# A change to a kernel

A Trainium2 kernel in Tile for eight cores. Each change is traced through the code before it is run; then its result is given, and at the end why.

## The inputs

From the reference program:

~~~python
kernel_name = 'mk_seq_preln_d1_jaxref_r8_0c5eb3'
~~~

The reference program's inputs, by name, type and shape, before any split over the cores:

~~~text
L0_attn_x: bfloat16 [32, 256, 128]
L0_attn_Wq: bfloat16 [128, 128]
L0_attn_Wk: bfloat16 [128, 128]
L0_attn_Wv: bfloat16 [128, 128]
L0_attn_Wo: bfloat16 [128, 128]
L0_ffn_gate_kernel: bfloat16 [128, 16]
L0_ffn_gate_bias: bfloat16 [16]
L0_ffn_w_gate: bfloat16 [16, 128, 64]
L0_ffn_w_up: bfloat16 [16, 128, 64]
L0_ffn_w_down: bfloat16 [16, 64, 128]
L0_ffn_sw_gate: bfloat16 [128, 128]
L0_ffn_sw_up: bfloat16 [128, 128]
L0_ffn_sw_down: bfloat16 [128, 128]
~~~

## The kernel

This version passes the check below.

~~~python
import ml_dtypes
import numpy as np
import concourse.bass as bass
import concourse.tile as tile
from concourse import mybir
from concourse.libnrt import PhysicalAddress, get_dma_mask_from_physical, logical_to_physical_core_id
from concourse.kernels.custom_comms.operand import DstId, remote_transfer
BF = mybir.dt.bfloat16
FH = mybir.dt.float16
F32 = mybir.dt.float32
ALU = mybir.AluOpType
ACTF = mybir.ActivationFunctionType
AX = mybir.AxisListType
DVE_HEADS = 5
ENG = mybir.EngineType
CORES = ("core_a", "core_b", "hbm")
def input_shard_spec():
    return {"L0_attn_x": (CORES, None, None)}
def _tables():
    ident = np.eye(128, dtype=np.float32)
    p = np.arange(128)[:, None] % 64
    up = (np.arange(128)[:, None] >= 64)
    i = np.arange(64)[None, :]
    own = (i >= p).astype(np.float32)
    nxt = (p > i).astype(np.float32)
    m0 = np.concatenate([np.where(up, nxt, own), np.where(up, own, nxt)], 1)
    m1 = np.concatenate([np.where(up, 0.0, own), np.where(up, own, nxt)], 1)
    heads = (((np.arange(128)[:, None] // 8) % 4) == np.arange(4)[None, :]).astype(np.float32)
    tie = np.broadcast_to(np.arange(16) * -1.2e-7, (128, 16)).astype(np.float32)
    return (np.concatenate([ident, m0, m1], 1).astype(ml_dtypes.bfloat16), ident.astype(np.float16),
            np.concatenate([heads, tie], 1).astype(np.float32))
def kernel(tc, ins, outs):
    nc = tc.nc
    out = outs[0]
    x = ins["L0_attn_x"]
    tb_b, tb_h, tb_f = _tables()
    table_b = nc.inline_tensor(tb_b, "table_b")
    table_h = nc.inline_tensor(tb_h, "table_h")
    table_f = nc.inline_tensor(tb_f, "table_f")
    comb_dram = nc.dram_tensor("comb_dram", [2, 16, 512], BF)
    from contextlib import ExitStack
    with ExitStack() as es:
        const = es.enter_context(tc.sbuf_pool(name="const", bufs=1))
        work = es.enter_context(tc.sbuf_pool(name="work", bufs=2))
        big = es.enter_context(tc.psum_pool(name="big", bufs=2))
        acc = es.enter_context(tc.psum_pool(name="acc", bufs=2))
        tr = es.enter_context(tc.psum_pool(name="tr", bufs=2))
        nc.scalar.preload_act_table_set("natural_log_exp_and_others")
        xs = const.tile([128, 8, 128], BF, name="xs")
        xv = x[:, :, :].rearrange("b (p k) c -> p b k c", k=2)
        xb = xs[:].rearrange("p (b k) c -> p b k c", k=2)
        wn = const.tile([128, 4, 128], BF, name="wn")
        cb_t = const.tile([128, 384], BF, name="cb_t")
        idh = const.tile([128, 128], FH, name="idh")
        cf = const.tile([128, 20], F32, name="cf")
        W = {nm: ins["L0_attn_W" + nm][:, :] for nm in "qkvo"}
        nc.sync.dma_start(out=xb[:, 0], in_=xv[:, 0])
        nc.scalar.dma_start(out=cb_t[:], in_=table_b[:, :])
        nc.gpsimd.dma_start(out=idh[:], in_=table_h[:, :])
        nc.sync.dma_start(out=wn[:, 0, :], in_=W["q"])
        nc.scalar.dma_start(out=wn[:, 1, :], in_=W["k"])
        nc.gpsimd.dma_start(out=xb[:, 2], in_=xv[:, 2])
        nc.sync.dma_start(out=xb[:, 1], in_=xv[:, 1])
        nc.scalar.dma_start(out=wn[:, 2, :], in_=W["v"])
        nc.gpsimd.dma_start(out=xb[:, 3], in_=xv[:, 3])
        nc.sync.dma_start(out=cf[:], in_=table_f[:, :])
        nc.sync.dma_start(out=wn[:, 3, :], in_=W["o"])
        gk = const.tile([128, 16], BF, name="gk")
        nc.sync.dma_start(out=gk[:], in_=ins["L0_ffn_gate_kernel"][:, :])
        gb = const.tile([128, 16], BF, name="gb")
        nc.sync.dma_start(out=gb[:], in_=ins["L0_ffn_gate_bias"][:].partition_broadcast(128))
        wg = const.tile([128, 9, 128], BF, name="wg")
        wu = const.tile([128, 9, 128], BF, name="wu")
        wd = const.tile([128, 9, 128], BF, name="wd")
        for w, a, bnm in ((wg, "w_gate", "sw_gate"), (wu, "w_up", "sw_up")):
            nc.sync.dma_start(out=w[:, 0:8, :].rearrange("p a (e m) -> p (a e) m", e=2),
                              in_=ins["L0_ffn_" + a][:, :, :].rearrange("e h m -> h e m"))
            nc.sync.dma_start(out=w[:, 8, :], in_=ins["L0_ffn_" + bnm][:, :])
        nc.sync.dma_start(out=wd[:, 0:8, :], in_=ins["L0_ffn_w_down"][:, :, :].flatten_outer_dims().rearrange("(a p) h -> p a h", p=128))
        nc.sync.dma_start(out=wd[:, 8, :], in_=ins["L0_ffn_sw_down"][:, :])
        idb = cb_t[:, 0:128]
        msk = cb_t[:, 128:384].rearrange("p (k f) -> p k f", k=2)
        vz = const.tile([128, 4, 2, 16, 9], FH, name="vz")
        vf = const.tile([128, 8, 16, 9], FH, name="vf")
        zero = const.tile([128, 512], BF, name="zero")
        bias = const.tile([128, 16], F32, name="bias")
        kc = const.tile([128, 4], F32, name="kc")
        nc.vector.memset(kc[:, 0:2], 1e-5)
        nc.vector.memset(kc[:, 2:4], -0.5)
        nc.vector.memset(vf[:, :, :, 8], 1.0)
        nc.vector.memset(zero[:], 0.0)
        nc.gpsimd.memset(vz[0:64, :, 1], 0.0)
        nc.gpsimd.memset(vz[64:128, :, 0], 0.0)
        xn = const.tile([128, 8, 128], FH, name="xn")
        xnT = const.tile([128, 1024], FH, name="xnT")
        kT = const.tile([128, 1024], FH, name="kT")
        qT = const.tile([128, 1024], FH, name="qT")
        qm = const.tile([128, 4, 1024], FH, name="qm")
        wt = const.tile([128, 4, 128], BF, name="wt")
        x1 = const.tile([128, 8, 128], F32, name="x1")
        xn2T = const.tile([128, 8, 128], FH, name="xn2T")
        lg = const.tile([128, 8, 16], F32, name="lg")
        mine = const.tile([128, 8, 128], BF, name="mine")
        every = [const.tile([128, 8, 512], BF, name="every%d" % k) for k in range(2)]
        scale = float(1.0 / np.sqrt(8.0))
        st_, mv_, rs_ = {}, {}, {}
        def ln_stats(key, src):
            st = work.tile([128, 2, 6], F32, name="st", bufs=3)
            mv = work.tile([128, 2, 2], F32, name="mv", bufs=3)
            for k in range(2):
                nc.vector.bn_stats(out=st[:, k, :], in_=src[:, k, :])
                nc.vector.bn_aggr(out=mv[:, k, :], in_=st[:, k, :])
            mv_[key] = mv
        def ln_rstd(key, pool=False):
            rs = work.tile([128, 2], F32, name="rs", bufs=3)
            mv = mv_[key]
            if pool:
                nc.gpsimd.tensor_tensor(out=rs[:], in0=mv[:, :, 1], in1=kc[:, 0:2], op=ALU.add)
                nc.gpsimd.tensor_tensor(out=rs[:], in0=rs[:], in1=kc[:, 2:4], op=ALU.pow)
            else:
                nc.scalar.activation(out=rs[:], in_=mv[:, :, 1], func=ACTF.Ln, bias=kc[:, 0:1])
                nc.scalar.activation(out=rs[:], in_=rs[:], func=ACTF.Exp, scale=-0.5)
            rs_[key] = rs
        def ln_apply(key, src, dst, eng):
            for k in range(2):
                eng.tensor_scalar(out=dst[:, k, :], in0=src[:, k, :], scalar1=mv_[key][:, k, 0:1], scalar2=rs_[key][:, k:k + 1],
                                  op0=ALU.subtract, op1=ALU.mult)
        def xsb(b):
            return xs[:, 2 * b:2 * b + 2, :]
        def prep0(b):
            ln_stats(("a", b), xsb(b))
        def prep1(b):
            ln_rstd(("a", b))
            ln_apply(("a", b), xsb(b), xn[:, 2 * b:2 * b + 2, :], nc.vector)
        def prep2(b):
            sl = slice(256 * b, 256 * b + 256)
            xp = tr.tile([128, 2, 128], FH, name="xp", tag="tr")
            for k in range(2):
                nc.tensor.transpose(xp[:, k, :], xn[:, 2 * b + k, :], idh[:])
            nc.vector.tensor_copy(out=xnT[:, sl].rearrange("c (p k) -> c p k", k=2), in_=xp[:].rearrange("c k p -> c p k"))
        def prep3(b):
            sl = slice(256 * b, 256 * b + 256)
            qk = acc.tile([128, 2, 256], F32, name="qk", tag="acc")
            for k in range(2):
                nc.tensor.matmul(qk[:, k, :], lhsT=wt[:, k, :], rhs=xnT[:, sl], start=True, stop=True)
            nc.scalar.copy(out=qT[:, sl], in_=qk[:, 0, :])
            if b < 1:
                nc.vector.tensor_copy(out=kT[:, sl], in_=qk[:, 1, :])
            else:
                nc.scalar.copy(out=kT[:, sl], in_=qk[:, 1, :])
            for j in range(4):
                eng = nc.vector
                eng.tensor_scalar(out=qm[:, j, sl], in0=qT[:, sl], scalar1=cf[:, j:j + 1], scalar2=None, op0=ALU.mult)
        def prep4(b):
            vp = tr.tile([128, 2, 16, 8], F32, name="vp", tag="tr")
            for k in range(2):
                t = 2 * b + k
                nc.tensor.matmul(vp[:, k].rearrange("p h d -> p (h d)"), lhsT=xnT[:, 128 * t:128 * t + 128], rhs=wt[:, 2, :], start=True, stop=True)
            nc.scalar.copy(out=vf[:, 2 * b:2 * b + 2, :, 0:8].rearrange("p t h d -> p (t h) d"), in_=vp[:].rearrange("p t h d -> p (t h) d"))
            nc.gpsimd.tensor_copy(out=vz[0:64, b, 0], in_=vf[0:64, 2 * b])
            nc.gpsimd.tensor_copy(out=vz[64:128, b, 1], in_=vf[64:128, 2 * b])
        o_, pt_, s_ = {}, {}, {}
        def score(u):
            t, rr = u // 2, u % 2
            hf = t % 2
            s = big.tile([128, 2, 4, 128], F32, name="s", tag="big")
            s_[u] = s
            for r2 in range(2):
                r = 2 * rr + r2
                rows = slice(32 * r, 32 * r + 32)
                nc.tensor.matmul(s[0:64, r2, :, :], lhsT=kT[rows, 128 * t:128 * t + 64],
                                 rhs=qm[rows, :, 128 * t:128 * t + 128], start=True, stop=True, tile_position=(32 * r, 0))
                lo = 128 * t + (128 if hf == 0 else 64)
                base = qm[rows, :, lo:lo + 64]
                rhs = bass.AP(base.tensor, base.offset, [base.ap[0], base.ap[1], [-64 if hf == 0 else 0, 2], base.ap[2]])
                nc.tensor.matmul(s[64:128, r2, :, :].rearrange("p j (k i) -> p j k i", k=2), lhsT=kT[rows, 128 * t + 64:128 * t + 128],
                                 rhs=rhs, start=True, stop=True, tile_position=(32 * r, 64))
        def prob(u):
            hf = (u // 2) % 2
            pt = work.tile([128, 8, 128], BF, name="pt", bufs=4)
            pt_[u] = pt
            nc.scalar.activation(out=pt[:], in_=s_[u][:].rearrange("p r j c -> p (r j) c"), func=ACTF.Exp, scale=scale)
            mk = msk[:, hf, :].unsqueeze(1)
            for eng, a, n in ((nc.vector, 0, DVE_HEADS), (nc.gpsimd, DVE_HEADS, 8 - DVE_HEADS)):
                if n:
                    eng.tensor_tensor(out=pt[:, a:a + n, :], in0=pt[:, a:a + n, :], in1=mk.to_broadcast([128, n, 128]), op=ALU.mult)
        def values(u):
            t, rr = u // 2, u % 2
            b, hf = t // 2, t % 2
            if u % 4 == 0:
                o = acc.tile([128, 2, 16, 9], F32, name="o", tag="acc")
                o_[b] = o
                nc.tensor.matmul(o[:].rearrange("p t h d -> p (t h d)"), lhsT=zero[:, 0:128], rhs=zero[:, 0:288], start=True, stop=False, skip_group_check=True)
            o, pt = o_[b], pt_[u]
            for k in range(8):
                h = 8 * rr + k
                if hf == 0:
                    nc.tensor.matmul(o[0:64, :, h, :], lhsT=pt[:, k, 0:64], rhs=vz[:, b, :, h, :], start=False, stop=False, skip_group_check=True)
                    nc.tensor.matmul(o[64:128, 0, h, :], lhsT=pt[:, k, 64:128], rhs=vf[:, t, h, :], start=False, stop=True, skip_group_check=True)
                else:
                    nc.tensor.matmul(o[:, 1, h, :], lhsT=pt[:, k, :], rhs=vf[:, t, h, :], start=False, stop=True, skip_group_check=True)
        hold = {}
        def post0(b):
            o = o_[b]
            rl = work.tile([128, 2, 16], F32, name="rl")
            nc.vector.reciprocal(out=rl[:], in_=o[:, :, :, 8])
            on = work.tile([128, 2, 16, 8], FH, name="on")
            nc.vector.tensor_tensor(out=on[:].rearrange("p t h d -> p (t h) d"), in0=o[:, :, :, 0:8].rearrange("p t h d -> p (t h) d"),
                                    in1=rl[:].rearrange("p t h -> p (t h)").unsqueeze(2).to_broadcast([128, 32, 8]), op=ALU.mult)
            hold["on", b] = on
        def post1(b):
            on = hold["on", b]
            op = tr.tile([128, 2, 128], FH, name="op", tag="tr")
            for k in range(2):
                nc.tensor.transpose(op[:, k, :], on[:, k].rearrange("p h d -> p (h d)"), idh[:])
            oT = work.tile([128, 2, 128], FH, name="oT")
            nc.scalar.copy(out=oT[:], in_=op[:])
            hold["oT", b] = oT
        def post2(b):
            ap = tr.tile([128, 2, 128], F32, name="ap", tag="tr")
            od = hold["oT", b][:].rearrange("c t p -> c (t p)").rearrange("c (p k) -> c k p", k=2)
            for k in range(2):
                nc.tensor.matmul(ap[:, k, :], lhsT=od[:, k, :], rhs=wt[:, 3, :], start=True, stop=True)
            xb1 = x1[:, 2 * b:2 * b + 2, :]
            nc.vector.tensor_tensor(out=xb1, in0=ap[:], in1=xsb(b), op=ALU.add)
            ln_stats(("f", b), xb1)
        def post3(b):
            ln_rstd(("f", b), pool=(b == 3))
            xn2 = work.tile([128, 2, 128], FH, name="xn2")
            ln_apply(("f", b), x1[:, 2 * b:2 * b + 2, :], xn2, nc.vector)
            hold["xn2", b] = xn2
        def post4(b):
            xn2 = hold["xn2", b]
            xp2 = tr.tile([128, 2, 128], FH, name="xp2", tag="tr")
            for k in range(2):
                nc.tensor.transpose(xp2[:, k, :], xn2[:, k, :], idh[:])
            nc.vector.tensor_copy(out=xn2T[:, 2 * b:2 * b + 2, :], in_=xp2[:])
        def post5(b):
            lp = tr.tile([128, 2, 16], F32, name="lp", tag="tr")
            for k in range(2):
                nc.tensor.matmul(lp[:, k, :], lhsT=xn2T[:, 2 * b + k, :], rhs=gk[:], start=True, stop=True)
            lb = lg[:, 2 * b:2 * b + 2, :]
            if b == 3:
                nc.scalar.activation(out=lb, in_=lp[:], func=ACTF.Tanh, scale=0.5)
                nc.vector.tensor_scalar(out=lb, in0=lb, scalar1=0.5, scalar2=0.5, op0=ALU.mult, op1=ALU.add)
            else:
                nc.scalar.activation(out=lb, in_=lp[:], func=ACTF.Exp, scale=-1.0)
                nc.vector.tensor_scalar(out=lb, in0=lb, scalar1=1.0, scalar2=None, op0=ALU.add)
                nc.vector.reciprocal(out=lb, in_=lb)
        cbs = {}
        def router(hb):
            T = 4
            e = lg[:, 4 * hb:4 * hb + 4, :]
            sc = work.tile([128, T, 16], F32, name="sc")
            nc.vector.tensor_tensor(out=sc[:], in0=e, in1=bias[:].unsqueeze(1).to_broadcast([128, T, 16]), op=ALU.add)
            s2 = sc[:].rearrange("p t (g k) -> p (t g) k", k=2)
            hi = work.tile([128, T * 8], F32, name="hi")
            ps = work.tile([128, T * 8], F32, name="ps")
            nc.vector.tensor_tensor(out=hi[:], in0=s2[:, :, 0], in1=s2[:, :, 1], op=ALU.max)
            nc.vector.tensor_tensor(out=ps[:], in0=s2[:, :, 0], in1=s2[:, :, 1], op=ALU.add)
            h2 = hi[:].rearrange("p (g k) -> p g k", k=2)
            p2 = ps[:].rearrange("p (g k) -> p g k", k=2)
            gs = work.tile([128, T * 4], F32, name="gs")
            nc.vector.tensor_tensor(out=gs[:], in0=h2[:, :, 0], in1=h2[:, :, 1], op=ALU.add)
            nc.vector.tensor_tensor(out=gs[:], in0=gs[:], in1=p2[:, :, 0], op=ALU.max)
            nc.vector.tensor_tensor(out=gs[:], in0=gs[:], in1=p2[:, :, 1], op=ALU.max)
            g2 = gs[:].rearrange("p (g k) -> p g k", k=2)
            gh = work.tile([128, T * 2], F32, name="gh")
            gl = work.tile([128, T * 2], F32, name="gl")
            nc.vector.tensor_tensor(out=gh[:], in0=g2[:, :, 0], in1=g2[:, :, 1], op=ALU.max)
            nc.vector.tensor_tensor(out=gl[:], in0=g2[:, :, 0], in1=g2[:, :, 1], op=ALU.min)
            gh2 = gh[:].rearrange("p (g k) -> p g k", k=2)
            gl2 = gl[:].rearrange("p (g k) -> p g k", k=2)
            ta = work.tile([128, T], F32, name="ta")
            tb = work.tile([128, T], F32, name="tb")
            nc.vector.tensor_tensor(out=ta[:], in0=gh2[:, :, 0], in1=gh2[:, :, 1], op=ALU.min)
            nc.vector.tensor_tensor(out=tb[:], in0=gl2[:, :, 0], in1=gl2[:, :, 1], op=ALU.max)
            nc.vector.tensor_tensor(out=ta[:], in0=ta[:], in1=tb[:], op=ALU.max)
            gm = work.tile([128, T, 4], F32, name="gm")
            nc.vector.tensor_tensor(out=gm[:], in0=gs[:].rearrange("p (t g) -> p t g", g=4),
                                    in1=ta[:].unsqueeze(2).to_broadcast([128, T, 4]), op=ALU.is_ge)
            mk = work.tile([128, T, 16], F32, name="mk")
            nc.vector.tensor_tensor(out=mk[:].rearrange("p t (g k) -> p (t g) k", k=4), in0=sc[:].rearrange("p t (g k) -> p (t g) k", k=4),
                                    in1=gm[:].rearrange("p t g -> p (t g)").unsqueeze(2).to_broadcast([128, T * 4, 4]), op=ALU.mult)
            t8 = work.tile([128, T, 8], F32, name="t8")
            for t in range(T):
                nc.vector.max(out=t8[:, t, :], in_=mk[:, t, :])
            sm = work.tile([128, T], F32, name="sm")
            nc.vector.tensor_reduce(out=sm[:], in_=t8[:, :, 0:4], axis=AX.X, op=ALU.add)
            nc.vector.tensor_scalar(out=sm[:], in0=sm[:], scalar1=1e-20, scalar2=None, op0=ALU.add)
            nc.vector.reciprocal(out=sm[:], in_=sm[:])
            ge = work.tile([128, T, 16], F32, name="ge")
            nc.vector.tensor_tensor(out=ge[:], in0=mk[:], in1=t8[:, :, 3:4].to_broadcast([128, T, 16]), op=ALU.is_ge)
            nc.vector.scalar_tensor_tensor(out=ge[:], in0=ge[:], scalar=2.5, in1=mk[:], op0=ALU.mult, op1=ALU.mult)
            cw = work.tile([128, 16, T], BF, name="cw")
            nc.vector.tensor_tensor(out=cw[:].rearrange("p e t -> p t e"), in0=ge[:], in1=sm[:].unsqueeze(2).to_broadcast([128, T, 16]), op=ALU.mult)
            cp = tr.tile([64, 128], BF, name="cp", tag="tr")
            nc.tensor.transpose(cp[:], cw[:].rearrange("p e t -> p (e t)"), idb)
            cT = work.tile([64, 128], BF, name="cT")
            nc.vector.tensor_copy(out=cT[:], in_=cp[:])
            nc.sync.dma_start(out=comb_dram[hb].rearrange("e (t p) -> (e t) p", p=128), in_=cT[:])
            cb = const.tile([128, 8, 512], BF, name="cb%d" % hb)
            v = comb_dram[hb].rearrange("(a e) n -> e a n", e=2)
            for s in range(2):
                nc.sync.dma_start(out=cb[64 * s:64 * s + 64, :, :], in_=v[s].unsqueeze(0).to_broadcast([64, 8, 512]))
            cbs[hb] = cb
        gu_, hh_, y_ = {}, {}, {}
        def gate_up(hb, a):
            rhs = xn2T[:, 4 * hb:4 * hb + 4, :].rearrange("p t c -> p (t c)")
            gu = big.tile([128, 2, 512], F32, name="gu", tag="big")
            nc.tensor.matmul(gu[:, 0, :], lhsT=wg[:, a, :], rhs=rhs, start=True, stop=True)
            nc.tensor.matmul(gu[:, 1, :], lhsT=wu[:, a, :], rhs=rhs, start=True, stop=True)
            gu_[hb, a] = gu
        def hidden(hb, a):
            gu = gu_[hb, a]
            sg = work.tile([128, 512], BF, name="sg", bufs=3)
            nc.scalar.activation(out=sg[:], in_=gu[:, 0, :], func=ACTF.Silu)
            hh = work.tile([128, 512], BF, name="hh", bufs=10)
            if a in (1, 3, 5):
                ub = work.tile([128, 512], BF, name="ub")
                nc.scalar.copy(out=ub[:], in_=gu[:, 1, :])
                nc.vector.tensor_tensor(out=hh[:], in0=ub[:], in1=sg[:], op=ALU.mult)
            else:
                nc.vector.tensor_tensor(out=hh[:], in0=gu[:, 1, :], in1=sg[:], op=ALU.mult)
            hh_[hb, a] = hh
        def combine(hb, a):
            hh = hh_[hb, a]
            if a < 8:
                eng = nc.gpsimd if a in (0, 2, 4) else nc.vector
                eng.tensor_tensor(out=hh[:], in0=hh[:], in1=cbs[hb][:, a, :], op=ALU.mult)
        def down(hb, a, first, last):
            if first:
                y = acc.tile([128, 4, 128], F32, name="y", tag="acc")
                y_[hb] = y
                nc.tensor.matmul(y[:].rearrange("p t c -> p (t c)"), lhsT=zero[:, 0:128], rhs=zero[:], start=True, stop=False, skip_group_check=True)
            y, hh = y_[hb], hh_[hb, a]
            for t in range(4):
                nc.tensor.matmul(y[:, t, :], lhsT=hh[:, 128 * t:128 * t + 128], rhs=wd[:, a, :], start=False, stop=last, skip_group_check=True)
            if last:
                nc.vector.tensor_tensor(out=mine[:, 4 * hb:4 * hb + 4, :], in0=y[:], in1=x1[:, 4 * hb:4 * hb + 4, :], op=ALU.add)
        cc = es.enter_context(tc.collective(replica_groups=[list(range(8))], shared_outs=[every[0][:], every[1][:]], sems=2))
        ov = out[:, :, :].rearrange("(r h b) (p k) c -> h p r b (k c)", r=8, h=2, k=2)
        def send(hb):
            src = mine[:, 4 * hb:4 * hb + 4, :]
            flat = src.rearrange("p t c -> p (t c)")
            for arm in tc.SwitchCoreId([ENG.Pool, ENG.SP]):
                rank = arm.logical % 8
                root = logical_to_physical_core_id(arm.logical - rank, arm.node_id_4, trn_type="TRN2")
                if rank:
                    pa = PhysicalAddress.from_phys(root)
                    cc.remote_dma_fused([remote_transfer(dst_ids=[DstId(rid=pa.rid, pnc=pa.pnc)],
                                                         dma_engine_mask=get_dma_mask_from_physical(arm.pa.phys, root),
                                                         remote_sem=cc.sems[hb].sem, src=flat, dst=every[hb][:, rank, :])])
                else:
                    cc.wait_entry_barrier(synchronizes=[])
                    inc = 0
                    for r in range(1, 8):
                        peer = logical_to_physical_core_id(arm.logical + r, arm.node_id_4, trn_type="TRN2")
                        inc += bin(get_dma_mask_from_physical(peer, arm.pa.phys)).count("1")
                    nc.sync.dma_start(out=ov[hb, :, 0], in_=src.rearrange("p (b k) c -> p b (k c)", k=2))
                    cc.wait_inc(cc.sems[hb], inc, acquire=[every[hb][:]])
                    for r in range(1, 8):
                        nc.sync.dma_start(out=ov[hb, :, r], in_=every[hb][:, r, :].rearrange("p (b f) -> p b f", b=2))
        with tc.manual_schedule(engines={ENG.PE, ENG.Activation}):
            wtp = tr.tile([128, 4, 128], BF, name="wtp", tag="tr")
            for k in range(3):
                nc.tensor.transpose(wtp[:, k, :], wn[:, k, :], idb)
            prep0(0)
            prep1(0)
            nc.scalar.copy(out=wt[:, 0:3, :], in_=wtp[:, 0:3, :])
            prep2(0)
            prep3(0)
            prep0(1)
            prep1(1)
            score(0)
            prep2(1)
            prep4(0)
            prob(0)
            score(1)
            prep3(1)
            prob(1)
            prep4(1)
            nc.tensor.transpose(wtp[:, 3, :], wn[:, 3, :], idb)
            nc.scalar.copy(out=wt[:, 3, :], in_=wtp[:, 3, :])
            nc.gpsimd.tensor_add(out=bias[:], in0=cf[:, 4:20], in1=gb[:])
            preps = [prep0, prep1, prep2, prep3, prep4]
            posts = [post0, post1, post2, post3, post4, post5]
            work_at = {}
            for b in (2, 3):
                for k, f in enumerate(preps):
                    work_at.setdefault(4 * (b - 2) + k - (k == 4), []).append((f, b))
            for b in range(4):
                for k, f in enumerate(posts):
                    work_at.setdefault(4 * b + 4 + k, []).append((f, b))
            order = (8, 1, 3, 5, 0, 2, 4, 6, 7)
            moe = [(hb, a) for hb in range(2) for a in order]
            LAG = 5
            gi = [0]
            def gate_next():
                if gi[0] < len(moe):
                    gate_up(*moe[gi[0]])
                    gi[0] += 1
            for u in range(16):
                if u > 1:
                    prob(u)
                if u + 2 < 16:
                    score(u + 2)
                else:
                    gate_next()
                if u > 0:
                    values(u - 1)
                for f, b in work_at.get(u, []):
                    f(b)
                if u == 14:
                    router(0)
            for i in range(len(moe) + LAG):
                if i == 0:
                    values(15)
                if i < len(moe):
                    hidden(*moe[i])
                    gate_next()
                for f, b in work_at.get(16 + i, []):
                    f(b)
                if i == 5:
                    router(1)
                if i >= LAG:
                    hb, a = moe[i - LAG]
                    combine(hb, a)
                    down(hb, a, a == order[0], a == order[-1])
                    if a == order[-1]:
                        send(hb)
~~~

## The check

Each version is built for the chip and then run in the instruction-level simulator with its race detector on. The run must end, and the outputs must be finite and agree with the reference within bounds. A version can fail by a data race, a semaphore race, a deadlock, NaN or inf, wrong values, a read of memory that it has not written, or a refusal by the build. The simulator fills memory that was never written with NaN and refuses most reads of bytes that still belong to an earlier tile. Tile gives a tile its slot at its first write; tiles of one tag take their slots in the order in which the code first writes them, while other ready work may be reordered; a deadlock over slots is found when the kernel is built. The race detector takes semaphore waits and drains, with what follows from them, as order. Queue order serves between TensorE's matmuls and transposes, except in the row-tile case below; on another engine it does not order a compute instruction's write after an earlier compute instruction's read, whatever the distance. It also counts as data races, when nothing orders them, two engines on one PSUM bank and 32-partition quadrant, reads included; two matmuls from different row tiles of one tiling mode into one bank and quadrant; and two Pool instructions in which different Q7 cores both read or both write the same 16 partitions, the cores being counted from each operand's start partition. A wait on an engine's compute instruction covers its earlier compute instructions. Most reads of SBUF or PSUM bytes last written under another tensor's name are refused, padding included.

## Change 1, to the kernel above

~~~diff
--- before.py
+++ after.py
@@ -127,38 +127,45 @@
                                   op0=ALU.subtract, op1=ALU.mult)
         def xsb(b):
             return xs[:, 2 * b:2 * b + 2, :]
-        def prep0(b):
+        hold = {}
+        def p_stats(b):
             ln_stats(("a", b), xsb(b))
-        def prep1(b):
+        def p_rstd(b):
             ln_rstd(("a", b))
+        def p_apply(b):
             ln_apply(("a", b), xsb(b), xn[:, 2 * b:2 * b + 2, :], nc.vector)
-        def prep2(b):
+        def p_tr(b):
+            xp = tr.tile([128, 2, 128], FH, name="xp", tag="tr")
+            for k in range(2):
+                nc.tensor.transpose(xp[:, k, :], xn[:, 2 * b + k, :], idh[:])
+            hold["xp", b] = xp
+        def p_xnT(b):
             sl = slice(256 * b, 256 * b + 256)
-            xp = tr.tile([128, 2, 128], FH, name="xp", tag="tr")
-            for k in range(2):
-                nc.tensor.transpose(xp[:, k, :], xn[:, 2 * b + k, :], idh[:])
-            nc.vector.tensor_copy(out=xnT[:, sl].rearrange("c (p k) -> c p k", k=2), in_=xp[:].rearrange("c k p -> c p k"))
-        def prep3(b):
+            nc.vector.tensor_copy(out=xnT[:, sl].rearrange("c (p k) -> c p k", k=2), in_=hold["xp", b][:].rearrange("c k p -> c p k"))
+        def p_qk(b):
             sl = slice(256 * b, 256 * b + 256)
             qk = acc.tile([128, 2, 256], F32, name="qk", tag="acc")
             for k in range(2):
                 nc.tensor.matmul(qk[:, k, :], lhsT=wt[:, k, :], rhs=xnT[:, sl], start=True, stop=True)
-            nc.scalar.copy(out=qT[:, sl], in_=qk[:, 0, :])
-            if b < 1:
-                nc.vector.tensor_copy(out=kT[:, sl], in_=qk[:, 1, :])
-            else:
-                nc.scalar.copy(out=kT[:, sl], in_=qk[:, 1, :])
-            for j in range(4):
-                eng = nc.vector
-                eng.tensor_scalar(out=qm[:, j, sl], in0=qT[:, sl], scalar1=cf[:, j:j + 1], scalar2=None, op0=ALU.mult)
-        def prep4(b):
+            hold["qk", b] = qk
+        def p_v(b):
             vp = tr.tile([128, 2, 16, 8], F32, name="vp", tag="tr")
             for k in range(2):
                 t = 2 * b + k
                 nc.tensor.matmul(vp[:, k].rearrange("p h d -> p (h d)"), lhsT=xnT[:, 128 * t:128 * t + 128], rhs=wt[:, 2, :], start=True, stop=True)
-            nc.scalar.copy(out=vf[:, 2 * b:2 * b + 2, :, 0:8].rearrange("p t h d -> p (t h) d"), in_=vp[:].rearrange("p t h d -> p (t h) d"))
+            hold["vp", b] = vp
+        def p_qT(b):
+            nc.scalar.copy(out=qT[:, 256 * b:256 * b + 256], in_=hold["qk", b][:, 0, :])
+        def p_kT(b, eng):
+            eng(out=kT[:, 256 * b:256 * b + 256], in_=hold["qk", b][:, 1, :])
+        def p_vf(b):
+            nc.scalar.copy(out=vf[:, 2 * b:2 * b + 2, :, 0:8].rearrange("p t h d -> p (t h) d"), in_=hold["vp", b][:].rearrange("p t h d -> p (t h) d"))
             nc.gpsimd.tensor_copy(out=vz[0:64, b, 0], in_=vf[0:64, 2 * b])
             nc.gpsimd.tensor_copy(out=vz[64:128, b, 1], in_=vf[64:128, 2 * b])
+        def p_qm(b):
+            sl = slice(256 * b, 256 * b + 256)
+            for j in range(4):
+                nc.vector.tensor_scalar(out=qm[:, j, sl], in0=qT[:, sl], scalar1=cf[:, j:j + 1], scalar2=None, op0=ALU.mult)
         o_, pt_, s_ = {}, {}, {}
         def score(u):
             t, rr = u // 2, u % 2
@@ -175,12 +182,13 @@
                 rhs = bass.AP(base.tensor, base.offset, [base.ap[0], base.ap[1], [-64 if hf == 0 else 0, 2], base.ap[2]])
                 nc.tensor.matmul(s[64:128, r2, :, :].rearrange("p j (k i) -> p j k i", k=2), lhsT=kT[rows, 128 * t + 64:128 * t + 128],
                                  rhs=rhs, start=True, stop=True, tile_position=(32 * r, 64))
-        def prob(u):
-            hf = (u // 2) % 2
+        def expo(u):
             pt = work.tile([128, 8, 128], BF, name="pt", bufs=4)
             pt_[u] = pt
             nc.scalar.activation(out=pt[:], in_=s_[u][:].rearrange("p r j c -> p (r j) c"), func=ACTF.Exp, scale=scale)
-            mk = msk[:, hf, :].unsqueeze(1)
+        def mask(u):
+            pt = pt_[u]
+            mk = msk[:, (u // 2) % 2, :].unsqueeze(1)
             for eng, a, n in ((nc.vector, 0, DVE_HEADS), (nc.gpsimd, DVE_HEADS, 8 - DVE_HEADS)):
                 if n:
                     eng.tensor_tensor(out=pt[:, a:a + n, :], in0=pt[:, a:a + n, :], in1=mk.to_broadcast([128, n, 128]), op=ALU.mult)
@@ -199,8 +207,7 @@
                     nc.tensor.matmul(o[64:128, 0, h, :], lhsT=pt[:, k, 64:128], rhs=vf[:, t, h, :], start=False, stop=True, skip_group_check=True)
                 else:
                     nc.tensor.matmul(o[:, 1, h, :], lhsT=pt[:, k, :], rhs=vf[:, t, h, :], start=False, stop=True, skip_group_check=True)
-        hold = {}
-        def post0(b):
+        def f_norm(b):
             o = o_[b]
             rl = work.tile([128, 2, 16], F32, name="rl")
             nc.vector.reciprocal(out=rl[:], in_=o[:, :, :, 8])
@@ -208,43 +215,55 @@
             nc.vector.tensor_tensor(out=on[:].rearrange("p t h d -> p (t h) d"), in0=o[:, :, :, 0:8].rearrange("p t h d -> p (t h) d"),
                                     in1=rl[:].rearrange("p t h -> p (t h)").unsqueeze(2).to_broadcast([128, 32, 8]), op=ALU.mult)
             hold["on", b] = on
-        def post1(b):
+        def f_otr(b):
             on = hold["on", b]
             op = tr.tile([128, 2, 128], FH, name="op", tag="tr")
             for k in range(2):
                 nc.tensor.transpose(op[:, k, :], on[:, k].rearrange("p h d -> p (h d)"), idh[:])
+            hold["op", b] = op
+        def f_oT(b):
             oT = work.tile([128, 2, 128], FH, name="oT")
-            nc.scalar.copy(out=oT[:], in_=op[:])
+            nc.scalar.copy(out=oT[:], in_=hold["op", b][:])
             hold["oT", b] = oT
-        def post2(b):
+        def f_wo(b):
             ap = tr.tile([128, 2, 128], F32, name="ap", tag="tr")
             od = hold["oT", b][:].rearrange("c t p -> c (t p)").rearrange("c (p k) -> c k p", k=2)
             for k in range(2):
                 nc.tensor.matmul(ap[:, k, :], lhsT=od[:, k, :], rhs=wt[:, 3, :], start=True, stop=True)
+            hold["ap", b] = ap
+        def f_x1(b):
             xb1 = x1[:, 2 * b:2 * b + 2, :]
-            nc.vector.tensor_tensor(out=xb1, in0=ap[:], in1=xsb(b), op=ALU.add)
+            nc.vector.tensor_tensor(out=xb1, in0=hold["ap", b][:], in1=xsb(b), op=ALU.add)
             ln_stats(("f", b), xb1)
-        def post3(b):
-            ln_rstd(("f", b), pool=(b == 3))
+        def f_rstd(b):
+            ln_rstd(("f", b), pool=(b >= 2))
+        def f_apply(b):
             xn2 = work.tile([128, 2, 128], FH, name="xn2")
             ln_apply(("f", b), x1[:, 2 * b:2 * b + 2, :], xn2, nc.vector)
             hold["xn2", b] = xn2
-        def post4(b):
-            xn2 = hold["xn2", b]
+        def f_tr(b):
             xp2 = tr.tile([128, 2, 128], FH, name="xp2", tag="tr")
             for k in range(2):
-                nc.tensor.transpose(xp2[:, k, :], xn2[:, k, :], idh[:])
-            nc.vector.tensor_copy(out=xn2T[:, 2 * b:2 * b + 2, :], in_=xp2[:])
-        def post5(b):
+                nc.tensor.transpose(xp2[:, k, :], hold["xn2", b][:, k, :], idh[:])
+            hold["xp2", b] = xp2
+        def f_xT(b):
+            nc.vector.tensor_copy(out=xn2T[:, 2 * b:2 * b + 2, :], in_=hold["xp2", b][:])
+        def f_lg(b):
             lp = tr.tile([128, 2, 16], F32, name="lp", tag="tr")
             for k in range(2):
                 nc.tensor.matmul(lp[:, k, :], lhsT=xn2T[:, 2 * b + k, :], rhs=gk[:], start=True, stop=True)
+            hold["lp", b] = lp
+        def f_sig(b):
             lb = lg[:, 2 * b:2 * b + 2, :]
-            if b == 3:
-                nc.scalar.activation(out=lb, in_=lp[:], func=ACTF.Tanh, scale=0.5)
+            if b >= 2:
+                nc.scalar.activation(out=lb, in_=hold["lp", b][:], func=ACTF.Tanh, scale=0.5)
+            else:
+                nc.scalar.activation(out=lb, in_=hold["lp", b][:], func=ACTF.Exp, scale=-1.0)
+        def f_sg2(b):
+            lb = lg[:, 2 * b:2 * b + 2, :]
+            if b >= 2:
                 nc.vector.tensor_scalar(out=lb, in0=lb, scalar1=0.5, scalar2=0.5, op0=ALU.mult, op1=ALU.add)
             else:
-                nc.scalar.activation(out=lb, in_=lp[:], func=ACTF.Exp, scale=-1.0)
                 nc.vector.tensor_scalar(out=lb, in0=lb, scalar1=1.0, scalar2=None, op0=ALU.add)
                 nc.vector.reciprocal(out=lb, in_=lb)
         cbs = {}
@@ -253,51 +272,72 @@
             e = lg[:, 4 * hb:4 * hb + 4, :]
             sc = work.tile([128, T, 16], F32, name="sc")
             nc.vector.tensor_tensor(out=sc[:], in0=e, in1=bias[:].unsqueeze(1).to_broadcast([128, T, 16]), op=ALU.add)
+            yield
             s2 = sc[:].rearrange("p t (g k) -> p (t g) k", k=2)
             hi = work.tile([128, T * 8], F32, name="hi")
             ps = work.tile([128, T * 8], F32, name="ps")
             nc.vector.tensor_tensor(out=hi[:], in0=s2[:, :, 0], in1=s2[:, :, 1], op=ALU.max)
+            yield
             nc.vector.tensor_tensor(out=ps[:], in0=s2[:, :, 0], in1=s2[:, :, 1], op=ALU.add)
+            yield
             h2 = hi[:].rearrange("p (g k) -> p g k", k=2)
             p2 = ps[:].rearrange("p (g k) -> p g k", k=2)
             gs = work.tile([128, T * 4], F32, name="gs")
             nc.vector.tensor_tensor(out=gs[:], in0=h2[:, :, 0], in1=h2[:, :, 1], op=ALU.add)
+            yield
             nc.vector.tensor_tensor(out=gs[:], in0=gs[:], in1=p2[:, :, 0], op=ALU.max)
+            yield
             nc.vector.tensor_tensor(out=gs[:], in0=gs[:], in1=p2[:, :, 1], op=ALU.max)
+            yield
             g2 = gs[:].rearrange("p (g k) -> p g k", k=2)
             gh = work.tile([128, T * 2], F32, name="gh")
             gl = work.tile([128, T * 2], F32, name="gl")
             nc.vector.tensor_tensor(out=gh[:], in0=g2[:, :, 0], in1=g2[:, :, 1], op=ALU.max)
+            yield
             nc.vector.tensor_tensor(out=gl[:], in0=g2[:, :, 0], in1=g2[:, :, 1], op=ALU.min)
+            yield
             gh2 = gh[:].rearrange("p (g k) -> p g k", k=2)
             gl2 = gl[:].rearrange("p (g k) -> p g k", k=2)
             ta = work.tile([128, T], F32, name="ta")
             tb = work.tile([128, T], F32, name="tb")
             nc.vector.tensor_tensor(out=ta[:], in0=gh2[:, :, 0], in1=gh2[:, :, 1], op=ALU.min)
+            yield
             nc.vector.tensor_tensor(out=tb[:], in0=gl2[:, :, 0], in1=gl2[:, :, 1], op=ALU.max)
+            yield
             nc.vector.tensor_tensor(out=ta[:], in0=ta[:], in1=tb[:], op=ALU.max)
+            yield
             gm = work.tile([128, T, 4], F32, name="gm")
             nc.vector.tensor_tensor(out=gm[:], in0=gs[:].rearrange("p (t g) -> p t g", g=4),
                                     in1=ta[:].unsqueeze(2).to_broadcast([128, T, 4]), op=ALU.is_ge)
+            yield
             mk = work.tile([128, T, 16], F32, name="mk")
             nc.vector.tensor_tensor(out=mk[:].rearrange("p t (g k) -> p (t g) k", k=4), in0=sc[:].rearrange("p t (g k) -> p (t g) k", k=4),
                                     in1=gm[:].rearrange("p t g -> p (t g)").unsqueeze(2).to_broadcast([128, T * 4, 4]), op=ALU.mult)
+            yield
             t8 = work.tile([128, T, 8], F32, name="t8")
             for t in range(T):
                 nc.vector.max(out=t8[:, t, :], in_=mk[:, t, :])
+            yield
             sm = work.tile([128, T], F32, name="sm")
             nc.vector.tensor_reduce(out=sm[:], in_=t8[:, :, 0:4], axis=AX.X, op=ALU.add)
+            yield
             nc.vector.tensor_scalar(out=sm[:], in0=sm[:], scalar1=1e-20, scalar2=None, op0=ALU.add)
+            yield
             nc.vector.reciprocal(out=sm[:], in_=sm[:])
+            yield
             ge = work.tile([128, T, 16], F32, name="ge")
             nc.vector.tensor_tensor(out=ge[:], in0=mk[:], in1=t8[:, :, 3:4].to_broadcast([128, T, 16]), op=ALU.is_ge)
+            yield
             nc.vector.scalar_tensor_tensor(out=ge[:], in0=ge[:], scalar=2.5, in1=mk[:], op0=ALU.mult, op1=ALU.mult)
+            yield
             cw = work.tile([128, 16, T], BF, name="cw")
             nc.vector.tensor_tensor(out=cw[:].rearrange("p e t -> p t e"), in0=ge[:], in1=sm[:].unsqueeze(2).to_broadcast([128, T, 16]), op=ALU.mult)
+            yield
             cp = tr.tile([64, 128], BF, name="cp", tag="tr")
             nc.tensor.transpose(cp[:], cw[:].rearrange("p e t -> p (e t)"), idb)
             cT = work.tile([64, 128], BF, name="cT")
             nc.vector.tensor_copy(out=cT[:], in_=cp[:])
+            yield
             nc.sync.dma_start(out=comb_dram[hb].rearrange("e (t p) -> (e t) p", p=128), in_=cT[:])
             cb = const.tile([128, 8, 512], BF, name="cb%d" % hb)
             v = comb_dram[hb].rearrange("(a e) n -> e a n", e=2)
@@ -361,68 +401,118 @@
                     cc.wait_inc(cc.sems[hb], inc, acquire=[every[hb][:]])
                     for r in range(1, 8):
                         nc.sync.dma_start(out=ov[hb, :, r], in_=every[hb][:, r, :].rearrange("p (b f) -> p b f", b=2))
-        with tc.manual_schedule(engines={ENG.PE, ENG.Activation}):
+        with tc.manual_schedule(engines={ENG.PE, ENG.Activation, ENG.DVE}):
             wtp = tr.tile([128, 4, 128], BF, name="wtp", tag="tr")
             for k in range(3):
                 nc.tensor.transpose(wtp[:, k, :], wn[:, k, :], idb)
-            prep0(0)
-            prep1(0)
+            p_stats(0)
+            p_rstd(0)
             nc.scalar.copy(out=wt[:, 0:3, :], in_=wtp[:, 0:3, :])
-            prep2(0)
-            prep3(0)
-            prep0(1)
-            prep1(1)
+            p_apply(0)
+            p_tr(0)
+            p_xnT(0)
+            p_qk(0)
+            p_stats(1)
+            p_rstd(1)
+            p_qT(0)
+            p_kT(0, nc.vector.tensor_copy)
+            p_qm(0)
             score(0)
-            prep2(1)
-            prep4(0)
-            prob(0)
             score(1)
-            prep3(1)
-            prob(1)
-            prep4(1)
+            expo(0)
+            p_v(0)
+            p_apply(1)
+            p_tr(1)
+            p_xnT(1)
+            p_qk(1)
+            p_vf(0)
+            p_qT(1)
+            p_kT(1, nc.scalar.copy)
+            mask(0)
+            p_qm(1)
+            p_v(1)
+            expo(1)
             nc.tensor.transpose(wtp[:, 3, :], wn[:, 3, :], idb)
+            p_vf(1)
             nc.scalar.copy(out=wt[:, 3, :], in_=wtp[:, 3, :])
+            mask(1)
             nc.gpsimd.tensor_add(out=bias[:], in0=cf[:, 4:20], in1=gb[:])
-            preps = [prep0, prep1, prep2, prep3, prep4]
-            posts = [post0, post1, post2, post3, post4, post5]
-            work_at = {}
+            act, dve, pe = {}, {}, {}
+            def at(d, step, f, *a):
+                d.setdefault(step, []).append((f, a))
             for b in (2, 3):
-                for k, f in enumerate(preps):
-                    work_at.setdefault(4 * (b - 2) + k - (k == 4), []).append((f, b))
+                z = 4 * (b - 2)
+                at(dve, z, p_stats, b)
+                at(act, z + 1, p_rstd, b)
+                at(dve, z + 2, p_apply, b)
+                at(pe, z + 2, p_tr, b)
+                at(dve, z + 3, p_xnT, b)
+                at(pe, z + 3, p_qk, b)
+                at(pe, z + 3, p_v, b)
+                at(act, z + 4, p_qT, b)
+                at(act, z + 4, p_kT, b, nc.scalar.copy)
+                at(act, z + 4, p_vf, b)
+                at(dve, z + 5, p_qm, b)
             for b in range(4):
-                for k, f in enumerate(posts):
-                    work_at.setdefault(4 * b + 4 + k, []).append((f, b))
+                z = 4 * b
+                at(dve, z + 5, f_norm, b)
+                at(pe, z + 5, f_otr, b)
+                at(act, z + 6, f_oT, b)
+                at(pe, z + 6, f_wo, b)
+                at(dve, z + 7, f_x1, b)
+                at(act, z + 8, f_rstd, b)
+                at(dve, z + 9, f_apply, b)
+                at(pe, z + 9, f_tr, b)
+                at(dve, z + 10, f_xT, b)
+                at(pe, z + 10, f_lg, b)
+                at(act, z + 11, f_sig, b)
+                at(dve, z + 12, f_sg2, b)
+            def run(d, step):
+                for f, a in d.get(step, []):
+                    f(*a)
             order = (8, 1, 3, 5, 0, 2, 4, 6, 7)
             moe = [(hb, a) for hb in range(2) for a in order]
             LAG = 5
             gi = [0]
+            chains = []
+            def drain(n):
+                for _ in range(n):
+                    if chains:
+                        try:
+                            next(chains[0])
+                        except StopIteration:
+                            chains.pop(0)
             def gate_next():
                 if gi[0] < len(moe):
                     gate_up(*moe[gi[0]])
                     gi[0] += 1
             for u in range(16):
                 if u > 1:
-                    prob(u)
+                    expo(u)
                 if u + 2 < 16:
                     score(u + 2)
-                else:
+                run(act, u)
+                run(dve, u)
+                if u >= 14:
                     gate_next()
+                if u > 1:
+                    mask(u)
                 if u > 0:
                     values(u - 1)
-                for f, b in work_at.get(u, []):
-                    f(b)
-                if u == 14:
-                    router(0)
+                run(pe, u)
             for i in range(len(moe) + LAG):
+                u = 16 + i
                 if i == 0:
                     values(15)
                 if i < len(moe):
                     hidden(*moe[i])
                     gate_next()
-                for f, b in work_at.get(16 + i, []):
-                    f(b)
-                if i == 5:
-                    router(1)
+                run(act, u)
+                run(dve, u)
+                if i in (0, 8):
+                    chains.append(router(i // 8))
+                drain(9)
+                run(pe, u)
                 if i >= LAG:
                     hb, a = moe[i - LAG]
                     combine(hb, a)
~~~

### Trace

1. Hunks in order.
 - `prep0..4` become `p_stats`, `p_rstd`, `p_apply`, `p_tr`, `p_xnT`, `p_qk`, `p_v`, `p_qT`, `p_kT`, `p_vf`, `p_qm`. Tiles `xp`, `qk`, `vp` pass through `hold`; tags `tr`, `acc`.
 - `prob` splits into `expo` and `mask` (`pt`, 4 slots).
 - `post0..5` become `f_norm` to `f_sg2`. The `pool` and Tanh branches now cover `b >= 2`.
 - `router` becomes a generator with yields; `cp` on tag `tr`.
 - `manual_schedule` gains `ENG.DVE`. The prologue is reordered, and work goes into `act`, `dve`, `pe`, run by step.
 - `drain(9)` advances the routers, started at i=0 and i=8.

2. Data order in the prologue. `p_rstd(0)` follows `p_stats(0)`, and `p_apply(0)`, `p_tr(0)`, `p_xnT(0)`, `p_qk(0)` follow in turn. The `wt` copy stands before `p_qk(0)`. `score(0)` and `score(1)` read `kT`/`qm` columns 0..255, which `p_kT(0)` and `p_qm(0)` write beforehand. `score(2)` at u=0 needs b=1, written by `p_kT(1)` and `p_qm(1)` in the prologue. `wt[:, 3]` is first read by `f_wo(0)` at step 6, long after its copy. No reader precedes its writer.

3. Tag `tr`, two one-bank slots. `wtp` keeps one slot until its fourth slice is copied, so the other slot serves `xp(0)`, `vp(0)`, `xp(1)`, `vp(1)`. Does `p_tr(1)` block forever? It is coded before `p_vf(0)`, the last reader of `vp(0)`. TensorE order is `score(0)`, `score(1)`, `p_v(0)`, `p_tr(1)`. ScalarE order before `p_vf(0)` is `p_rstd(1)`, `p_qT(0)`, `expo(0)`. These need `p_stats(1)`, `p_qk(0)` and `score(0)`, all ahead of `p_tr(1)` on their queues. `p_vf(0)` itself needs `p_v(0)`. The release therefore arrives without `p_tr(1)`. The inversion crosses engines and forms no cycle.

4. The VectorE side of the same place. Its order is `p_stats(1)`, `p_kT(0)`, `p_qm(0)`, `p_apply(1)`, `p_xnT(1)`, `mask(0)`. `p_xnT(1)` waits for `p_tr(1)`, hence for `p_vf(0)`. Does ScalarE need anything from VectorE behind `p_xnT(1)` to reach `p_vf(0)`? `expo(0)` needs only the scores, and those need `p_qm(0)`, which is earlier. `vp(1)` then takes the slot after `p_xnT(1)`. The fourth `wtp` transpose writes a slot `wtp` already owns.

5. Tag `tr` in the steady state. Step 2 `xp(2)` is read at dve 3; step 3 `vp(2)` is read at act 4; step 5 `op(0)` is read at act 6. Step 6 writes `xp(3)` and `ap(0)`, both read at dve 7; step 7 writes `vp(3)`, read at act 8. Step 9 writes `xp2(0)` and `op(1)`, read at dve 10 and act 10; step 10 writes `lp(0)` and `ap(1)`, read at step 11. Steps 13/14, 17/18 repeat this. `act` and `dve` run before `pe` in every step, so the readers precede the next writers.

6. The router adds a tile. Yields: sc 1, hi 2, ps 3, gs 4 to 6, gh 7, gl 8, ta/tb/ta 9 to 11, gm 12, mk 13, t8 14, sm 15 to 17, ge 18 and 19, cw 20, cT 21; the 22nd `next` ends it. With nine per trip, i=2 issues `cp` and the DMAs. At u=18 `f_oT(3)` and `f_xT(2)` have already been issued, freeing both slots. The order is `cp`, `lp(2)`, `ap(3)`. `ap(3)` needs a slot back, and `cT`'s VectorE copy precedes it. That copy waits only for `cp`. It closes.

7. Does `combine` find `cbs[hb]` and filled logits? `cbs[0]` is set at i=2; its first use is a=1 at i=6. `cbs[1]` is started at i=8 and set at i=10, first used at i=15. Router 0 needs `f_sg2(1)` at step 4+12=16, i=0, run before `chains.append`. Router 1 needs `f_sg2(3)` at step 24, i=8, again first. `bias` is written in the prologue. Every row is written before its read.

8. Tag `acc`, two slots: qk0, qk1, o0 (u=1), qk2 (pe 3), o1 (u=5), qk3 (pe 7), o2 (u=9), o3 (u=13), y0 (i=5), y1 (i=14). At pe 3, o0 is live while qk1 is already read. qk2 is read at act 4, before o1. qk3 at pe 7 takes o0's slot, freed by `f_norm(0)` at dve 5. qk3 is read at act 8, before o2. o3 finds o1 released at dve 9. `f_norm(3)` at 17 follows `values(15)` at 16. There is always a free slot.

9. Tag `big`, two slots of two banks. At u, `expo(u)` precedes `score(u+2)`; `gate_next` at u=14 and 15 follows `expo(14)` and `expo(15)`. `gate_up(0, 8)` at u=14 reads `xn2T` tiles 0..3; `f_xT(1)` runs at dve 14 just before. Moe index 9, the first hb=1, is issued at i=7 (u=23); `f_xT(3)` is at 22. The attention blocks: `p_qm(2)` at 5 against `score(8)` at u=6; `p_qm(3)` at 9 against `score(12)` at u=10; `p_vf(3)` at 8 against `values(12)` at u=13.

10. SBUF slots. `mv` (3 bufs) lives from stats to apply: a2 0..2, a3 4..6, f0 7..9, f1 11..13, f2 15..17, f3 19..21, one at a time. `pt(u)` is freed by `values(u)` one step later, within 4. `hh` lives 5 trips against 10. `on`, `oT`, `xn2` are consumed one step later. Names and sizes are unchanged, so space does not grow.

11. PSUM conflicts and operand legality. `p_qT(0)` on ScalarE and `p_kT(0)` on VectorE read one `qk` bank. The Trainium skill, PSUM page, counts even two reads on one bank and quadrant as a collision. Both are accesses of one tile, and Tile serializes same-bank pairs of two engines. Score matmuls of rows r and r+1 go to separate banks by `r2`, as 4×128 F32 is 2 KiB. The Pool branch for b=2 reads only SBUF (`mv`, `kc`), so GpSimd never touches PSUM.

12. Fixed VectorE order and same-engine hazards. The Trainium skill's VectorE page says its DRAIN does not make a read after write safe, so the router chain needs waits. Those come from Tile's dependency tracking on tiles, which `manual_schedule` fixes in order but does not bypass. No `tile_critical` is added.

13. Values. For b=2, `0.5*tanh(x/2)+0.5` equals `1/(1+exp(-x))`, and `(x+1e-5)^-0.5` equals the Ln/Exp form. Small rounding differences could move a near-tied expert; that is remote.

14. Forecast: no cycle, missing writer or unowned slot is found. The riskiest new access is `p_tr(1)` writing the slot of `vp(0)` before its reader in the code; `p_vf(0)`, reachable on ScalarE after `expo(0)`, closes it. A pass is expected.

Verdict before the run: it passes the check (chance of passing: 87 in 100).

### Result

The version passed the check.

## Why change 1 passed

A near version read memory that it had not written, or went out of bounds:

~~~text
concourse.bass_interp.WorkerFailure: Worker process crashed during simulation: 1 (exit code 1), 2 (exit code 1), 3 (exit code 1), 4 (exit code 1), 5 (exit code 1), 6 (exit code 1), 7 (exit code 1), 8 (exit code 1)
Worker 1 raised RuntimeError: Attempt to read data for sbuf tensor xn2T_157 (id: 28) accessed memory that's partially uninitialized
(The other workers' errors are in this exception's `raised`, and on stderr.)
~~~

From that version to this one:

~~~diff
--- before.py
+++ after.py
@@ -492,8 +492,8 @@
                 if u + 2 < 16:
                     score(u + 2)
-                else:
-                    gate_next()
                 run(act, u)
                 run(dve, u)
+                if u >= 14:
+                    gate_next()
                 if u > 1:
                     mask(u)
~~~

The easiest place to break is the first `gate_up`. At u=14 `gate_next()` issues `gate_up(0, 8)`, whose `rhs` is `xn2T[:, 4 * hb:4 * hb + 4, :]`, tiles 0 to 3. Tiles 0 and 1 come from `f_xT(0)` at step 10. Tiles 2 and 3 come from `f_xT(1)`, placed by `at(dve, z + 10, f_xT, b)` with z=4, so at step 14 itself. In this version `run(dve, u)` stands before `if u >= 14: gate_next()`, so the write is traced first and the matmul depends on it.

The near version called `gate_next()` in the `else` of `if u + 2 < 16`, ahead of `run(dve, u)`. The matmul then read `xn2T` with tiles 2 and 3 unwritten, which fits the message "partially uninitialized" on `xn2T_157`. The message names the tensor but not the instruction. The two versions differ only in the place of this call, and at u=15 tiles 0 to 3 are already written, so the call at u=14 is the faulty read.

The rule: a read coded before its write gets no dependency on that write and, where nothing has written those bytes before, meets unwritten bytes. For the second half `gate_up(1, 8)` comes at i=7, u=23, after `f_xT(3)` at 22. The slot reuse on `tr` and `acc` also closes: each reader is reachable without the tile that waits for its slot.

The trace in hindsight. Step 9 decided it: it placed `f_xT(1)` at dve 14 just before `gate_up(0, 8)`, the order that the near version reversed. Step 14 ranked `p_tr(1)` as the riskiest access instead; the run shows no slot deadlock there.

Step 10 is false in "`on`, `oT`, `xn2` are consumed one step later". `f_norm` and `f_otr` are both at z + 5, `f_oT` and `f_wo` at z + 6, `f_apply` and `f_tr` at z + 9, so each is consumed in the same step. The slots still suffice.

Step 2 is false in "`score(2)` at u=0 needs b=1". `score(2)` has t=1 and reads columns inside 0..255, which belong to b=0. The first score that needs b=1 is `score(4)`, issued at u=2. The order still holds, since `p_kT(1)` and `p_qm(1)` are in the prologue.

The result settles step 13's doubt about near-tied experts for the check's inputs. It settles nothing about the chip.

To carry over. When helpers are split into per-engine step tables, compute the step of each tile's writer and compare it with every read coded in that same step, especially a direct call such as `gate_next()` that stands outside the tables.
